# A change to a kernel

A Trainium2 kernel in raw Bass. Each change is traced through the code before it is run; then its result is given, and at the end why.

## The inputs

From the reference program:

~~~python
kernel_name = 'mk_adaln_d1_jaxref_r4_69b49a'
~~~

The reference program's inputs, by name, type and shape:

~~~text
L0_attn_out: float32 [4, 2048, 256]
L0_attn_Ww: float32 [256, 256]
L0_attn_Wr: float32 [256, 256]
L0_attn_decay: float32 [4]
L0_attn_log_alpha: float32 [4]
L0_ffn_w1_w: float32 [1024, 256]
L0_ffn_w1_s: float32 [1024]
L0_ffn_w2_w: float32 [1024, 256]
L0_ffn_w2_s: float32 [1024]
L0_ffn_h1_w: float32 [1024, 1024]
L0_ffn_h1_s: float32 [1024]
L0_ffn_h2_w: float32 [1024, 1024]
L0_ffn_h2_s: float32 [1024]
L0_ffn_w3_w: float32 [256, 1024]
L0_ffn_w3_s: float32 [256]
L0_c: float32 [4, 256]
L0_wmod: float32 [256, 1536]
~~~

## The kernel

This version passes the check below. Parts that the changes do not touch are left out, as marked.

~~~python
from contextlib import ExitStack
import numpy as np
import concourse.bass as bass
from concourse import mybir
F32 = mybir.dt.float32
F32R = mybir.dt.float32r
I32 = mybir.dt.int32
ACT = mybir.ActivationFunctionType
ALU = mybir.AluOpType
AX = mybir.AxisListType
P = 128
B, T, D = 4, 2048, 256
H, DH, C = 4, 64, 64
HID = 1024
KT = D // P
HK = HID // P
NB = 2
NG = B // NB
NP = NB * (H // 2)
STEPS = (T // P) * NG
TOK = NB * P
LEVELS = 6
HB = C // 2
EPS = 1e-5
# ... lines 25 to 28 left out
BLOCKS = BLK_W3 + HK * KT
SLOT = 8
SLOTS = BLOCKS // SLOT
STAGES = 4
EARLY = 2 * STAGES
CO_ID, CO_EYE = 0, P
CO_MASK = CO_EYE + HB
CO_UP = CO_MASK + LEVELS * C
CO_DIST = CO_UP + C
CO_TURN = CO_DIST + 1
CO_ROW = CO_TURN + P
CO_BLK = CO_ROW + P
CO_E = CO_BLK + 2
CO_N = CO_E + 1
def constants():
# ... lines 44 to 46 left out
    c[:, CO_ID:CO_ID + P] = np.eye(P)
    c[:, CO_EYE:CO_EYE + HB] = j % HB == np.arange(HB)[None, :]
    c[:, CO_MASK:CO_MASK + C] = -1.0 * ((j >> 1 == i >> 1) & (j > i))
    for k in range(1, LEVELS - 1):
        c[:, CO_MASK + k * C:CO_MASK + (k + 1) * C] = (
            (j >> (k + 1) == i >> (k + 1)) & ((i >> k) % 2 == 1) & ((j >> k) % 2 == 0))
    k = LEVELS - 1
    c[:, CO_MASK + k * C:CO_MASK + (k + 1) * C] = (j >= HB) & (i < HB)
    c[:, CO_UP:CO_UP + C] = i > j
    c[:, CO_DIST] = np.abs(p[:, 0] - (C - 1))
    c[:, CO_TURN:CO_TURN + P] = (p // C == p.T // C) & (j + j.T == C - 1)
    c[C - 1, CO_ROW:CO_ROW + P] = 1.0
    for k in range(2):
        c[:, CO_BLK + k] = j[:, 0] // HB == k
    c[:, CO_E] = np.e
    return c
def selectors():
    return np.repeat(np.eye(B, dtype=np.float32), P, axis=1)
def half(k):
    return slice(C * k, C * k + C)
def adaln_block(nc, x, wts, wv, wr, wmod, cT, scales, s3, decay, const, sel, out):
    pow_dram = nc.dram_tensor("decay_powers", (H, P), F32, kind="Internal").ap()
    with ExitStack() as ctx:
        def sb(name, shape, dt=F32, c=ctx):
            return c.enter_context(nc.sbuf_tensor(name, [P] + list(shape), dt))
        def sem(name):
            return ctx.enter_context(nc.semaphore(name))
        def sems(name, n):
            return [sem(f"{name}{i}") for i in range(n)]
        duo = [ctx.enter_context(nc.psum_tensor(f"duo{i}", [P, 2, 512], F32)) for i in range(2)]
        solo = [ctx.enter_context(nc.psum_tensor(f"solo{i}", [P, 512], F32)) for i in range(2)]
        mlp = [ctx.enter_context(nc.psum_tensor(f"mlp{i}", [P, 512], F32)) for i in range(2)]
        w_hi = sb("w_hi", [BLOCKS, P], F32R)
        wv_sb = sb("wv_sb", [KT, D])
        wr_sb = sb("wr_sb", [KT, D])
        con = sb("con", [CO_N])
        scale_sb = sb("scale_sb", [4, HK])
        mods = sb("mods", [B, 4, D])
        sa, ca1, ga, gbs = (mods[:, :, k, :] for k in range(4))
        cb1 = sb("cb1", [KT, B])
        sbm = sb("sbm", [KT, B])
        level_mask = sb("level_mask", [LEVELS, 2, H // 2, C])
        intra_mask = sb("intra_mask", [2, NB, H // 2, C])
        head_decay = sb("head_decay", [H // 2, 2, C])
# ... lines 91 to 105 left out
        row_diff = sb("row_diff", [1])
        x_in = sem("x_in")
        decay_in, const_in, c_in, small_in, wst_in = sem("decay_in"), sem("const_in"), sem("c_in"), sem("small_in"), sems("wst_in", STAGES)
        hi_done, diff_done, row_done, gate_done, spread = sem("hi_done"), sem("diff_done"), sem("row_done"), sem("gate_done"), sems("spread", 2)
        exp_ready, gamma_mid, gamma_ready, pow_ready = sem("exp_ready"), sem("gamma_mid"), sem("gamma_ready"), sem("pow_ready")
        pow_turned, pow_row, pow_out, pow_in, pow_full = sem("pow_turned"), sem("pow_row"), sem("pow_out"), sem("pow_in"), sem("pow_full")
        flag_col, flag_row, flag_max, flag_set = sem("flag_col"), sem("flag_row"), sem("flag_max"), sem("flag_set")
        silu_done, mod_full, mod_spread, col_full = sem("silu_done"), sem("mod_full"), sem("mod_spread"), sem("col_full")
        pool_done = sem("pool_done")
        def load_slot(sp, u):
            if u >= STAGES:
                sp.wait_ge(diff_done, u - STAGES + 1)
            sp.dma_start(wst[u % STAGES][:], wts[u]).then_inc(wst_in[u % STAGES], 16)
        def high_part(act, u):
            act.wait_ge(wst_in[u % STAGES], 16 * (u // STAGES + 1))
            act.copy(w_hi[:, SLOT * u:SLOT * (u + 1), :], wst[u % STAGES][:].rearrange("p (b n) -> p b n", n=P)).then_inc(hi_done, 1)
        def differs(dve, u):
            dve.wait_ge(hi_done, u + 1)
            if u > 0:
                dve.wait_ge(diff_done, u)
            dve.scalar_tensor_tensor(diff[:], wst[u % STAGES][:], 1.0,
                                     w_hi[:, SLOT * u:SLOT * (u + 1), :].bitcast(F32).rearrange("p b n -> p (b n)"),
                                     ALU.mult, ALU.not_equal, accum_out=slot_diff[:, u:u + 1]).then_inc(diff_done, 1)
        with ExitStack() as tmp:
# ... lines 130 to 137 left out
            NPAIR = H // 2
# ... lines 139 to 144 left out
            DEC_PAIR, DEC_ALL, DEC_ALPHA = slice(0, NPAIR), slice(NPAIR, NPAIR + H), slice(NPAIR + H, NPAIR + H + NPAIR)
            with nc.Block() as block:
                @block.sync
                def _(sp):
                    sp.dma_start(dec[:], decay).then_inc(decay_in, 16)
                    sp.dma_start(con[:], const).then_inc(const_in, 16)
                    sp.dma_start(xin[:], x[0:NB, 0:P, :].rearrange("b p d -> p b d")).then_inc(x_in, 16)
                    sp.dma_start(wst[0][:], wts[0]).then_inc(wst_in[0], 16)
# ... lines 153 to 179 left out
                def _(pool):
# ... lines 181 to 185 left out
                    pool.wait_ge(pool_done, 3)
                    pool.tensor_tensor(gam[:], con[:, CO_E:CO_E + 1].to_broadcast([P, 2 * NPAIR + H]), edec[:], ALU.pow).then_inc(exp_ready, 1)
                    pool.wait_ge(gamma_ready, 1)
                    pool.tensor_tensor(powers[:], gam[:, DEC_ALL], con[:, CO_DIST:CO_DIST + 1].to_broadcast([P, H]), ALU.pow).then_inc(pow_ready, 1)
                    pool.tensor_tensor(chunk_decay[:], gam[:, DEC_PAIR], chunk_decay[:], ALU.pow)
                    pool.memset(minus_half[:], -0.5)
# ... lines 192 to 196 left out
                def _(dve):
# ... lines 198 to 203 left out
                    def tables():
                        dve.wait_ge(pow_full, 2)
                        near_pow = solo[0][:, 0:H * C].rearrange("p (k n) -> p k n", n=C)
                        for k in range(LEVELS):
                            m = con[:, CO_MASK + k * C:CO_MASK + (k + 1) * C]
                            dve.tensor_tensor(level_mask[:, k].rearrange("p e q n -> p (e q) n"), near_pow, m.unsqueeze(1).to_broadcast([P, H, C]), ALU.mult)
                        up = con[:, CO_UP:CO_UP + C].unsqueeze(1).to_broadcast([P, NPAIR, C])
                        for e in range(2):
                            for b in range(NB):
# ... lines 213 to 249 left out
                        differs(dve, EARLY // 2 + b)
                    for h in range(NPAIR):
                        dve.tensor_scalar(wr_sb[:, h, :], wr_sb[:, h, :], gam[:, NPAIR + H + h:NPAIR + H + h + 1], None, ALU.mult)
                @block.tensor
                def _(pe):
                    pe.wait_ge(pow_ready, 1)
                    pe.transpose(solo[1][0:H, 0:P], powers[:], con[:, CO_ID:CO_ID + P]).then_inc(pow_turned, 1)
                    pe.wait_ge(silu_done, 1)
                    for i, bank in enumerate((duo[0][0:B, 0, :], duo[0][0:B, 1, :], duo[1][0:B, 0, :])):
                        for k in range(KT):
                            mm = pe.matmul(bank, scT[:, k, :], wmod_sb[:, k, 2 * D * i:2 * D * (i + 1)], start=k == 0, stop=k == KT - 1)
                    mm.then_inc(mod_full, 1)
                    for q in range(2 * KT):
                        for k in range(KT):
                            mm = pe.matmul(mlp[0][:, B * q:B * q + B], wmod_sb[:, k, 3 * D + q * P:3 * D + (q + 1) * P],
                                           scT[:, k, :], start=k == 0, stop=k == KT - 1)
                    mm.then_inc(col_full, 1)
                    pe.wait_ge(pow_in, 32)
                    flat = hank[:].rearrange("p h n -> p (h n)")
                    pe.matmul(solo[0][:, 0:H * C], con[:, CO_TURN:CO_TURN + P], flat, start=True, stop=True).then_inc(pow_full, 1)
                    pe.matmul(solo[1][:, 0:H * C], con[:, CO_ROW:CO_ROW + P], flat, start=True, stop=True).then_inc(pow_full, 1)
                    pe.wait_ge(gate_done, 4)
                    for b in range(B):
                        if b >= 2:
                            for i in range(2):
                                pe.wait_ge(spread[i], b - 1)
                        for i in range(2):
                            mm = pe.matmul(duo[b % 2][:, i, :], sel_sb[0:B, b, :], row[0:B, 2 * i:2 * i + 2, :].rearrange("p k d -> p (k d)"),
                                           start=True, stop=True)
                        mm.then_inc(mod_spread, 1)
        main(nc, ctx, sb, sem, sems, locals())
def main(nc, ctx, sb, sem, sems, env):
    (x, wts, out, duo, solo, mlp, w_hi, wv_sb, wr_sb, con, scale_sb, ca1, sa, ga, gbs, cb1, sbm, level_mask, intra_mask,
     head_decay, tail_decay, chunk_decay, minus_half, flag_i, state, rT, xin, last, act_hi, act_lo, slot_diff, any_diff, row_diff) = (env[k] for k in (
        "x", "wts", "out", "duo", "solo", "mlp", "w_hi", "wv_sb", "wr_sb", "con", "scale_sb", "ca1", "sa", "ga", "gbs", "cb1", "sbm",
        "level_mask", "intra_mask", "head_decay", "tail_decay", "chunk_decay", "minus_half", "flag_i", "state", "rT",
        "xin", "last", "act_hi", "act_lo", "slot_diff", "any_diff", "row_diff"))
    x_in, const_in, diff_done, flag_col, flag_row, flag_max, flag_set, load_slot, high_part, differs = (env[k] for k in (
        "x_in", "const_in", "diff_done", "flag_col", "flag_row", "flag_max", "flag_set", "load_slot", "high_part", "differs"))
    ident = con[:, CO_ID:CO_ID + P]
    st1 = sb("st1", [NB, 6])
    mv1 = sb("mv1", [NB, 2])
    ve1 = sb("ve1", [NB])
    rstd1 = sb("rstd1", [NB])
    h = sb("h", [NB, D])
    r = sb("r", [NB, D])
    ss = sb("ss", [NB * H])
    ssm = sb("ssm", [NB * H])
    rinv = sb("rinv", [NB * H])
    gah = sb("gah", [NB, D])
    base = sb("base", [NB, D])
    hT = sb("hT", [KT, NB, P])
    v = sb("v", [NB, D])
    kg = sb("kg", [NP, 2, DH])
    gram = sb("gram", [2, NP, C])
    intra = sb("intra", [2, NP, C])
    rg = sb("rg", [NP, P])
    lv = [sb(f"lv{i}", [2, NP, C]) for i in range(2)]
    near = lv[0][:].rearrange("p e q n -> p (e q) n")
    inv = sb("inv", [2 * NP, HB])
    inv_t = sb("inv_t", [2 * NP, HB])
    invT = sb("invT", [2, NP, C])
    mi = sb("mi", [2 * NP, HB])
    vn = sb("vn", [NP, 2, DH])
    o_state = sb("o_state", [NP, P])
    oT = sb("oT", [NP, P])
    x1 = [sb(f"x1_{i}", [NB, D]) for i in range(2)]
    st2 = sb("st2", [NB, 6])
    mv2 = sb("mv2", [NB, 2])
    ve2 = sb("ve2", [NB])
    rstd2 = sb("rstd2", [NB])
    xn2 = sb("xn2", [NB, D])
    h2 = sb("h2", [KT, NB, P])
    xh = sb("xh", [KT, TOK], F32R)
    xl = sb("xl", [KT, TOK], F32R)
    gate = [sb(f"gate{i}", [TOK]) for i in range(2)]
    full = [sb(f"full{i}", [TOK]) for i in range(2)]
    y = sb("y", [NB, D])
    unused = sb("unused", [1])
    w_full = sb("w_full", [SLOT, P])
    ln1_stats, ln1_mv, ln1_ve, ln1_rstd = sem("ln1_stats"), sem("ln1_mv"), sem("ln1_ve"), sem("ln1_rstd")
    h_mid, h_ready, sq_ready, ss_ready = sem("h_mid"), sem("h_ready"), sem("sq_ready"), sem("ss_ready")
    ss_floor, rinv_ready, r_ready, gah_ready, base_ready = (sem(k) for k in (
        "ss_floor", "rinv_ready", "r_ready", "gah_ready", "base_ready"))
    hT_full, hT_ready, rT_full, rT_carry, rT_ready = (sem(k) for k in ("hT_full", "hT_ready", "rT_full", "rT_carry", "rT_ready"))
    v_full, v_ready, kg_ready = sem("v_full"), sem("v_ready"), sem("kg_ready")
    keys_in, last_in = sem("keys_in"), sem("last_in")
    gram_full, intra_ready, rg_ready = sem("gram_full"), sem("intra_ready"), sem("rg_ready")
    near_ready, gram_ready, silu_loaded = sems("near_ready", 2), sems("gram_ready", 2), sem("silu_loaded")
    inv_sum, inv_ready, inv_t_ready, invT_ready = sem("inv_sum"), sems("inv_ready", LEVELS), sems("inv_t_ready", LEVELS), sem("invT_ready")
    lv_ready, mi_full, mi_ready, upd_full = (sems(k, LEVELS) for k in ("lv_ready", "mi_full", "mi_ready", "upd_full"))
    pred_full, u_ready, vn_full, vn_ready, ds_full, state_ready = (sems(k, 2) for k in (
        "pred_full", "u_ready", "vn_full", "vn_ready", "ds_full", "state_ready"))
    o_state_ready, oT_ready, ao_full, ao_scaled, x1_ready = sem("o_state_ready"), sem("oT_ready"), sem("ao_full"), sem("ao_scaled"), sem("x1_ready")
    ln2_stats, ln2_mv, ln2_ve, ln2_rstd, xn2_ready = (sem(k) for k in (
        "ln2_stats", "ln2_mv", "ln2_ve", "ln2_rstd", "xn2_ready"))
    h2T_full, h2_ready, xh_ready, xl_ready = sem("h2T_full"), sem("h2_ready"), sem("xh_ready"), sem("xl_ready")
    l_full, l_act, l_ready = sems("l_full", 3), sems("l_act", 3), sems("l_ready", 3)
    prod_ready, l1_hi = sem("prod_ready"), sem("l1_hi")
    y_full, y_mid, y_ready = sems("y_full", NB), sems("y_mid", NB), sem("y_ready")
    y_out = sem("y_out")
    w_in = sem("w_in")
    y_half = sems("y_half", NB)
    layers = [(name, m) for name in ("l1", "l2", "l3") for m in range(HK)]
    chain = [(name, k) for k in range(1, LEVELS) for name in ("mi", "upd")]
    chain += [(name, c) for c in range(2) for name in ("pred", "new", "state")] + [("attn_out", 0)]
    mixed = [("start", 0), ("y", 0), ("ln2", 0), ("y", 1), ("values", 0), ("gram", 0), ("keys", 0)]
    next_layer = iter(layers)
    for k, item in enumerate(chain):
        fill = 2 if k < HK // 2 else 0 if item == ("pred", 0) else 1
        mixed += [next(next_layer) for _ in range(fill)] + [item]
    mixed += list(next_layer) + [("norm2", 0)]
    def put_after(item, *new):
        at = mixed.index(item) + 1
        mixed[at:at] = new
    put_after(("l1", 1), ("turn", 0))
    put_after(("upd", 2), ("intra", 0))
    for k in range(1, LEVELS - 1):
        put_after(("upd", k), ("turn", k))
    next_norm = {("turn", 2): "stats", ("turn", 3): "norm", ("turn", 4): "unit"}
    slot_at = {layers[(len(layers) - 4) * i // (SLOTS - EARLY)]: EARLY + i for i in range(SLOTS - EARLY)}
    def walk(part, now_on, pre=None, split=None):
        has_att, has_mlp, has_y, has_next = now_on
        for name, k in mixed:
            if name == "y":
                if has_y:
                    part(name, k)
            elif name in ("l1", "l2", "l3", "ln2"):
                if has_mlp:
                    part(name, k)
                elif has_att and split and (name, k) in slot_at:
                    split(slot_at[name, k])
            elif has_att:
                part(name, k)
            if has_next and pre and (name, k) in next_norm:
                pre(next_norm[name, k])
    ALL = (True, True, True, True)
    def first_step(step):
        step(0, 0, 0, (True, False, False, True))
    def run(eng, step):
        step(1, 1, 0, (True, True, False, True))
        step(2, 0, 1, ALL)
        with eng.Fori(2, STEPS // 2) as i:
            step(2 * i - 1, 1, i - 1, ALL)
            step(2 * i, 0, i, ALL)
        step(STEPS - 1, 1, STEPS // 2 - 1, (True, True, True, False))
        step(STEPS, 0, STEPS // 2, (False, True, True, False))
        step(STEPS + 1, 1, STEPS // 2, (False, False, True, False))
    def after(eng, semaphore, value):
        if not isinstance(value, int) or value > 0:
            eng.wait_ge(semaphore, value)
    def tokens(dram, g, t):
        rows = slice(t * P, (t + 1) * P) if isinstance(t, int) else bass.ds(t * P, P)
        return dram[g * NB:(g + 1) * NB, rows, :].rearrange("b p d -> p b d")
    def pairs(ap):
        return ap.rearrange("p (q n) -> p q n", q=NP)
    def grams(e):
        return duo[1][:, e, 0:NP * (C + 1)].rearrange("p (q n) -> p q n", n=C + 1)
    def nth(n, k):
        return HK * n - (HK - 1 - k)
    blocks = [(q, c, e) for q in range(NP) for c, e in ((0, 0), (1, 1), (0, 1), (1, 0))]
    quarters = [(e, q, c, i) for e in range(2) for q in range(NP) for c in range(2) for i in range(2)]
    def quarter(c, i):
        return slice(C * c + HB * i, C * c + HB * i + HB)
    def of_head(ap):
        return ap.rearrange("p (k n) -> p k n", n=HB)
    pair_of = [(b, hp) for b in range(NB) for hp in range(H // 2)]
    UNITS = 3 * HK + 2 * NB
    unit = {key: u for u, key in enumerate(layers)} | {("y", b): 3 * HK + 2 * b for b in range(NB)}
    def units_done(m, u):
        return UNITS * m - (UNITS - 1 - u)
    with nc.Block() as block:
        @block.sync
        def _(sp):
            def load(parts):
                for dst, blk, count in parts:
                    sp.dma_start(w_full[:, dst:dst + count, :],
                                 wts[blk // SLOT].rearrange("p (b n) -> p b n", n=P)[:, blk % SLOT:blk % SLOT + count, :]).then_inc(w_in, 32 // len(parts))
            def load_layers(m):
                for k in range(HK):
                    if k == 0:
                        after(sp, y_full[NB - 1], m - 1)
                    else:
                        sp.wait_ge(l_full[0], nth(m, k - 1))
                    load([(KT * i, w + KT * k, KT) for i, w in enumerate((BLK_W1, BLK_W2))])
                for i, w in ((1, BLK_H1), (2, BLK_H2)):
                    for k in range(HK):
                        if k == 0:
                            sp.wait_ge(l_full[i - 1], nth(m, HK - 1))
                        else:
                            sp.wait_ge(l_full[i], nth(m, k - 1))
                        load([(0, w + HK * k, HK)])
            def load_last(m):
                for k in range(NB):
                    if k == 0:
                        sp.wait_ge(l_full[2], nth(m, HK - 1))
                    else:
                        sp.wait_ge(y_full[k - 1], m)
                    load([(0, BLK_W3, SLOT)])
                    sp.wait_ge(y_half[k], m)
                    load([(0, BLK_W3 + SLOT, SLOT)])
            def program(general):
                run(sp, lambda *args: step(general, *args))
            kg_rows = kg[:].rearrange("p (b q) e d -> p b (q e d)", b=NB)
            def keys(g):
                sp.dma_start(kg_rows[1:P], r[0:P - 1]).then_inc(keys_in, 16)
                sp.dma_start(kg_rows[0:1], last[g][0:1]).then_inc(keys_in, 16)
            def last_token(n, g):
                sp.wait_ge(kg_ready, n + 1)
                sp.dma_start(last[g][0:1], r[P - 1:P]).then_inc(last_in, 16)
            def step(general, n, g, t, now_on):
# ... lines 461 to 468 left out
                if has_y:
                    if general:
                        load_last(n - 1)
                    sp.wait_ge(y_ready, n - 1)
                    sp.dma_start(tokens(out, g, t - 1), y[:]).then_inc(y_out, 16)
                if has_mlp and general:
                    load_layers(n)
            sp.wait_ge(r_ready, 1)
            keys(0)
            sp.wait_ge(base_ready, 1)
            sp.dma_start(xin[:], tokens(x, 1, 0)).then_inc(x_in, 16)
            last_token(0, 0)
            for u in range(EARLY + STAGES, SLOTS):
                load_slot(sp, u)
            sp.wait_ge(flag_set, 1)
            any_low = sp.value_load(flag_i[0:1, 0:1], min_val=0, max_val=1)
            with sp.If(any_low > 0):
                program(True)
            with sp.Else():
                program(False)
            sp.wait_ge(y_out, 16 * STEPS)
        @block.gpsimd
        def _(pool):
            def rsqrt(dst, src, done):
                pool.tensor_tensor(dst[:], src[:], minus_half[:, 0:src.shape[1]], ALU.pow).then_inc(done, 1)
            def pre(name, nxt):
                if name == "stats":
                    pool.wait_ge(ln1_ve, nxt)
                    rsqrt(rstd1, ve1, ln1_rstd)
                if name == "norm":
                    pool.wait_ge(ss_floor, nxt)
                    rsqrt(rinv, ssm, rinv_ready)
            def residual(g, nxt, now):
                pool.wait_ge(h_ready, nxt)
                pool.tensor_tensor(gah[:], h[:], ga[:, g * NB:(g + 1) * NB, :], ALU.mult).then_inc(gah_ready, 1)
                pool.wait_ge(gah_ready, nxt)
                if now is not None:
                    pool.wait_ge(x1_ready, now)
                pool.tensor_tensor(base[:], xin[:], gah[:], ALU.add).then_inc(base_ready, 1)
            def step(n, g, t, now_on):
                now, has_next = n + 1, now_on[3]
                def part(name, k):
                    if name == "start":
                        pool.wait_ge(rT_ready, now)
                        pool.tensor_tensor(rg[:].rearrange("p (b q) n -> p b q n", b=NB),
                                           rT[g][:, :, 1:P + 1].rearrange("p (b q) n -> p b q n", b=NB),
                                           head_decay[:].rearrange("p q c n -> p q (c n)").unsqueeze(1).to_broadcast([P, NB, H // 2, P]),
                                           ALU.mult).then_inc(rg_ready, 1)
                    if name == "gram" or (name == "mi" and k < LEVELS - 1):
                        level = k + 1
                        if level == 2:
                            pool.wait_ge(inv_sum, now)
                        if level >= 3:
                            pool.wait_ge(mi_full[level - 2], now)
                        for e in range(2):
                            if level == 1:
                                pool.wait_ge(gram_ready[e], now)
                            ins = pool.tensor_tensor(lv[level % 2][:, e].rearrange("p (b q) n -> p b (q n)", b=NB),
                                                     gram[:, e].rearrange("p (b q) n -> p b (q n)", b=NB),
                                                     level_mask[:, level, e].rearrange("p q n -> p (q n)").unsqueeze(1).to_broadcast([P, NB, P]), ALU.mult)
                        ins.then_inc(lv_ready[level], 1)
                    if name == "attn_out":
                        pool.wait_ge(ln2_ve, now)
                        rsqrt(rstd2, ve2, ln2_rstd)
                        if has_next:
                            residual(1 - g, n + 2, now)
                walk(part, now_on, lambda name: pre(name, n + 2))
            pre("stats", 1)
            pre("norm", 1)
            residual(0, 1, None)
            first_step(step)
            run(pool, step)
        @block.scalar
        def _(act):
            def step(n, g, t, now_on):
                now = n + 1
                def part(name, k):
                    if name == "start":
                        act.wait_ge(hT_full, now)
                        act.copy(hT[:].rearrange("p k b n -> p (k b n)"), duo[0][:, 0, :]).then_inc(hT_ready, 1)
                    if name == "values":
                        act.wait_ge(v_full, now)
                        act.copy(v[:].rearrange("p b n -> p (b n)"), solo[0][:]).then_inc(v_ready, 1)
                    if name == "gram":
                        act.wait_ge(gram_full, now)
                        for e in range(2):
                            if e == 1:
                                act.wait_ge(near_ready[0], now)
                            act.copy(gram[:, e], grams(e)[:, :, 0:C]).then_inc(gram_ready[e], 1)
                    if name == "mi":
                        act.wait_ge(mi_full[k], now)
                        act.copy(mi[:].rearrange("p k n -> p (k n)"), duo[0][:, 0, 0:2 * NP * HB]).then_inc(mi_ready[k], 1)
                    if name == "turn" and k == LEVELS - 2:
                        act.wait_ge(inv_t_ready[k], now)
                        for i in range(2):
                            act.activation(invT[:].rearrange("p e q n -> p (e q) n")[:, :, HB * i:HB * (i + 1)], inv_t[:],
                                           ACT.Identity, scale=con[:, CO_BLK + i:CO_BLK + i + 1])
                    if name == "upd" and k == LEVELS - 1:
                        act.wait_ge(upd_full[k], now)
                        for c in range(2):
                            ins = act.activation(invT[quarter(c, 0)].rearrange("p e q n -> p (e q) n")[:, :, HB:C],
                                                 of_head(duo[0][quarter(c, 0), 1, 0:2 * NP * HB]), ACT.Copy, scale=-1.0)
                        ins.then_inc(invT_ready, 1)
                    if name == "new":
                        act.wait_ge(vn_full[k], now)
                        act.copy(vn[half(k)].rearrange("p q e n -> p (q e n)"), solo[1][half(k), :]).then_inc(vn_ready[k], 1)
                    if name == "state" and k == 1:
                        act.wait_ge(ds_full[1], now)
                        act.copy(o_state[:].rearrange("p q n -> p (q n)"), duo[0][:, 1, :]).then_inc(o_state_ready, 1)
                    if name == "ln2":
                        act.wait_ge(h2T_full, n)
                        for kt in range(KT):
                            for b in range(NB):
                                ins = act.activation(h2[:, kt, b, :], solo[1][:, (kt * NB + b) * P:(kt * NB + b + 1) * P], ACT.Identity,
                                                     bias=sbm[:, kt, (1 - g) * NB + b:(1 - g) * NB + b + 1],
                                                     scale=cb1[:, kt, (1 - g) * NB + b:(1 - g) * NB + b + 1])
                        ins.then_inc(h2_ready, 1)
                    if name == "norm2":
                        after(act, silu_loaded, n)
                        act.activation(unused[:], con[:, CO_E:CO_E + 1], ACT.Silu).then_inc(silu_loaded, 1)
                    if name == "l1":
                        act.wait_ge(l_full[0], nth(n, k))
                        if k >= 2:
                            act.wait_ge(prod_ready, nth(n, k - 2))
                        act.activation(gate[k % 2][:], mlp[k % 2][:, 0:TOK], ACT.Silu,
                                       scale=scale_sb[:, 0, k:k + 1]).then_inc(l_act[0], 1)
                        for j in ([k - 1] if k > 0 else []) + ([k] if k == HK - 1 else []):
                            act.wait_ge(prod_ready, nth(n, j))
                            act.copy(act_hi[0][:, j, :], full[j % 2][:]).then_inc(l1_hi, 1)
                    if name in ("l2", "l3"):
                        layer = 1 if name == "l2" else 2
                        act.wait_ge(l_full[layer], nth(n, k))
                        if k >= 2:
                            act.wait_ge(l_ready[layer], nth(n, k - 2))
                        else:
                            act.wait_ge(l_ready[layer - 1], nth(n, HK - 2 + k))
                        s = scale_sb[:, layer + 1, k:k + 1]
                        act.activation(full[k % 2][:], mlp[k % 2][:, 0:TOK], ACT.Gelu, scale=s)
                        act.activation(act_hi[layer % 2][:, k, :], mlp[k % 2][:, 0:TOK], ACT.Gelu, scale=s).then_inc(l_act[layer], 1)
                walk(part, now_on, split=lambda slot: high_part(act, slot))
            first_step(step)
            run(act, step)
        @block.vector
        def _(dve):
            def norm_stats(src, st, mv, ve, count, stats_done, mv_done, ve_done):
                for b in range(NB):
                    ins = dve.bn_stats(st[:, b, :], src[:, b, :])
                ins.then_inc(stats_done, 1)
                dve.wait_ge(const_in, 16)
                dve.wait_ge(stats_done, count)
                for b in range(NB):
                    ins = dve.bn_aggr(mv[:, b, :], st[:, b, :])
                ins.then_inc(mv_done, 1)
                dve.wait_ge(mv_done, count)
                dve.tensor_scalar(ve[:], mv[:, :, 1], EPS, None, ALU.add).then_inc(ve_done, 1)
            def pre(name, g, nxt):
                if name == "stats":
                    dve.wait_ge(x_in, 16 * nxt)
                    norm_stats(xin, st1, mv1, ve1, nxt, ln1_stats, ln1_mv, ln1_ve)
                if name == "norm":
                    dve.wait_ge(ln1_rstd, nxt)
                    after(dve, base_ready, nxt - 1)
                    for b in range(NB):
                        ins = dve.scalar_tensor_tensor(h[:, b, :], xin[:, b, :], mv1[:, b, 0:1], ca1[:, g * NB + b, :], ALU.subtract, ALU.mult)
                    ins.then_inc(h_mid, 1)
                    dve.wait_ge(h_mid, nxt)
                    for b in range(NB):
                        ins = dve.scalar_tensor_tensor(h[:, b, :], h[:, b, :], rstd1[:, b:b + 1], sa[:, g * NB + b, :], ALU.mult, ALU.add)
                    ins.then_inc(h_ready, 1)
                    dve.wait_ge(h_ready, nxt)
                    after(dve, last_in, 16 * (nxt - 1))
                    dve.tensor_tensor(r[:], h[:], h[:], ALU.mult).then_inc(sq_ready, 1)
                    dve.wait_ge(sq_ready, nxt)
                    dve.tensor_reduce(ss[:], r[:].rearrange("p b (h d) -> p (b h) d", h=H), AX.X, ALU.add).then_inc(ss_ready, 1)
                    dve.wait_ge(ss_ready, nxt)
                    dve.tensor_scalar(ssm[:], ss[:], 1e-24, None, ALU.max).then_inc(ss_floor, 1)
                if name == "unit":
                    dve.wait_ge(rinv_ready, nxt)
                    dve.tensor_tensor(r[:].rearrange("p b (h d) -> p (b h) d", h=H), h[:].rearrange("p b (h d) -> p (b h) d", h=H),
                                      rinv[:].unsqueeze(2).to_broadcast([P, NB * H, DH]), ALU.mult).then_inc(r_ready, 1)
            def step(n, g, t, now_on):
                now = n + 1
                def low_part(layer, k):
                    dve.tensor_tensor(act_lo[layer % 2][:, k, :], full[k % 2][:], act_hi[layer % 2][:, k, :].bitcast(F32),
                                      ALU.subtract).then_inc(l_ready[layer], 1)
                def part(name, k):
                    if name == "start":
                        dve.wait_ge(rT_full, now)
# ... lines 657 to 664 left out
                    if name == "gram":
# ... lines 666 to 672 left out
                        dve.wait_ge(near_ready[1], now)
                        dve.tensor_tensor(inv[:], near[:, :, 0:HB], near[:, :, HB:C], ALU.add).then_inc(inv_sum, 1)
                        dve.wait_ge(inv_sum, now)
                        dve.tensor_tensor(inv[:], inv[:], con[:, CO_EYE:CO_EYE + HB].unsqueeze(1).to_broadcast([P, 2 * NP, HB]), ALU.add).then_inc(inv_ready[0], 1)
                    if name == "upd" and k < LEVELS - 1:
                        dve.wait_ge(upd_full[k], now)
                        dve.tensor_tensor(inv[:], inv[:], of_head(duo[0][:, 1, 0:2 * NP * HB]), ALU.subtract).then_inc(inv_ready[k], 1)
                    if name == "turn":
                        dve.wait_ge(inv_ready[k], now)
                        dve.transpose(inv_t[:].rearrange("p k n -> p (k n)"), inv[:].rearrange("p k n -> p (k n)")).then_inc(inv_t_ready[k], 1)
                    if name == "intra":
                        dve.wait_ge(gram_ready[1], now)
                        for e in range(2):
                            ins = dve.tensor_tensor(intra[:, e], grams(e)[:, :, 1:C + 1], intra_mask[:, e].rearrange("p b q n -> p (b q) n"), ALU.mult)
                        ins.then_inc(intra_ready, 1)
                    if name == "pred":
                        if k == 0:
                            dve.wait_ge(v_ready, now)
# ... lines 691 to 693 left out
                    if name == "state":
# ... lines 695 to 697 left out
                        for q in range(H // 2):
                            ins = dve.scalar_tensor_tensor(s[:, q], s[:, q], chunk_decay[:, q:q + 1], ds[:, q], ALU.mult, ALU.add)
                        ins.then_inc(state_ready[k], 1)
                        if k == 1:
                            dve.wait_ge(o_state_ready, now)
# ... lines 703 to 714 left out
                    if name == "norm2":
                        dve.wait_ge(ln2_rstd, now)
                        for b in range(NB):
                            ins = dve.tensor_scalar(xn2[:, b, :], x1[g][:, b, :], mv2[:, b, 0:1], rstd2[:, b:b + 1], ALU.subtract, ALU.mult)
                        ins.then_inc(xn2_ready, 1)
                    if name == "ln2":
                        dve.wait_ge(h2_ready, n)
# ... lines 722 to 725 left out
                    if name == "l1":
# ... lines 727 to 730 left out
                        dve.scalar_tensor_tensor(full[k % 2][:], up, s, gate[k % 2][:], ALU.mult, ALU.mult).then_inc(prod_ready, 1)
                        for j in ([k - 1] if k > 0 else []) + ([k] if k == HK - 1 else []):
                            dve.wait_ge(l1_hi, nth(n, j))
                            low_part(0, j)
                    if name in ("l2", "l3"):
                        layer = 1 if name == "l2" else 2
                        dve.wait_ge(l_act[layer], nth(n, k))
                        low_part(layer, k)
                    if name == "y":
# ... lines 740 to 744 left out
                        dve.wait_ge(y_mid[k], m)
                        ins = dve.tensor_tensor(y[:, k, :], y[:, k, :], x1[g][:, k, :], ALU.add)
                        if k == NB - 1:
                            ins.then_inc(y_ready, 1)
                walk(part, now_on, lambda name: pre(name, 1 - g, n + 2), lambda slot: differs(dve, slot))
            for name in ("stats", "norm", "unit"):
# ... lines 751 to 760 left out
        def _(pe):
            def program(general):
                run(pe, lambda *args: step(general, *args))
            def step(general, n, g, t, now_on):
                now = n + 1
                def weights_in(m, u):
                    pe.wait_ge(w_in, 32 * units_done(m, u))
                def product(dst, w, parts, is_first, is_last):
                    for i, part in enumerate(parts):
                        general_ops = (w[1], part.bitcast(F32)) if general else (w[0], part)
                        mm = pe.matmul(dst, *general_ops, start=is_first and i == 0, stop=is_last and i == 1)
                    return mm
                def layer(name, k):
# ... lines 774 to 789 left out
                    if name in ("l2", "l3"):
                        i = 1 if name == "l2" else 2
                        hi, lo = act_hi[(i - 1) % 2], act_lo[(i - 1) % 2]
                        w = (BLK_H1 if i == 1 else BLK_H2) + HK * k
                        if k < 2:
                            pe.wait_ge(prod_ready if i == 1 else l_act[i - 1], nth(n, HK - 2 + k))
                        if k >= 2:
                            pe.wait_ge(l_act[i], nth(n, k - 2))
# ... lines 798 to 804 left out
                def last_layer(k):
# ... lines 806 to 810 left out
                    for j in range(HK):
                        if k == 0:
                            pe.wait_ge(l_ready[2], nth(m, j))
                        u, first = unit["y", k] + j // (HK // 2), KT * (j % (HK // 2))
                        if general and first == 0:
                            weights_in(m, u)
                        w3 = w_hi[:, BLK_W3 + KT * j:BLK_W3 + KT * (j + 1), :].rearrange("p a n -> p (a n)")
                        w3_full = w_full[:, first:first + KT, :].rearrange("p a n -> p (a n)")
                        for i, part in enumerate((hi, lo)):
                            ops = (part[:, j, rows].bitcast(F32), w3_full) if general else (part[:, j, rows], w3)
                            mm = pe.matmul(mlp[k][:, 0:D], *ops, start=j == 0 and i == 0, stop=j == HK - 1 and i == 1)
                        if general and j == HK // 2 - 1:
                            mm.then_inc(y_half[k], 1)
                    mm.then_inc(y_full[k], 1)
                def part(name, k):
# ... lines 826 to 845 left out
                    if name == "gram":
# ... lines 847 to 851 left out
                        mm.then_inc(gram_full, 1)
                    if name == "mi":
                        pe.wait_ge(const_in, 16)
                        pe.wait_ge(lv_ready[k], now)
                        pe.wait_ge(inv_ready[k - 1] if k < LEVELS - 1 else inv_t_ready[k - 1], now)
                        for e, q, c, i in quarters:
                            if k < LEVELS - 1:
                                rows = quarter(c, i)
                                mm = pe.matmul(of_head(duo[0][rows, 0, 0:2 * NP * HB])[:, e * NP + q, :], lv[k % 2][rows, e, q, HB * i:HB * (i + 1)],
                                               inv[rows, e * NP + q, :], start=True, stop=True)
                            elif i == 1:
                                mm = pe.matmul(of_head(duo[0][quarter(c, 0), 0, 0:2 * NP * HB])[:, e * NP + q, :], lv[k % 2][quarter(c, 1), e, q, 0:HB],
                                               inv_t[quarter(c, 1), e * NP + q, :], start=True, stop=True)
                        mm.then_inc(mi_full[k], 1)
                    if name == "upd":
                        pe.wait_ge(const_in, 16)
                        if k < LEVELS - 1:
                            pe.wait_ge(inv_t_ready[k - 1], now)
                        pe.wait_ge(mi_ready[k], now)
                        left = inv_t if k < LEVELS - 1 else inv
                        for e, q, c, i in quarters:
                            rows = quarter(c, i)
                            if k < LEVELS - 1 or i == 0:
                                mm = pe.matmul(of_head(duo[0][rows, 1, 0:2 * NP * HB])[:, e * NP + q, :], left[rows, e * NP + q, :],
                                               mi[rows, e * NP + q, :], start=True, stop=True)
                        mm.then_inc(upd_full[k], 1)
                    if name == "pred":
                        pe.wait_ge(const_in, 16)
                        if k == 0:
                            pe.wait_ge(intra_ready, now)
                        else:
                            pe.wait_ge(state_ready[0], now)
                        for q in range(NP):
# ... lines 885 to 888 left out
                    if name == "new":
# ... lines 890 to 893 left out
                        for q, (b, hp) in enumerate(pair_of):
                            for e in range(2):
                                hd = hp * 2 + e
                                mm = pe.matmul(solo[1][half(k), q * P + DH * e:q * P + DH * e + DH], invT[half(k), e, q, :],
                                               v[half(k), b, hd * DH:(hd + 1) * DH], start=True, stop=True)
                        mm.then_inc(vn_full[k], 1)
# ... lines 900 to 936 left out
INPUTS = ("x", "wts", "wv", "wr", "wmod", "cT", "scales", "s3", "decay", "const", "sel")
def kernel(**inputs):
# ... lines 939 to 941 left out
    def turned(w):
        o, i = w.shape
        return w.reshape(o // P, P, i // P, P).transpose(3, 0, 2, 1).reshape(P, -1, P)
# ... lines 945 to 964 left out
    aps = [nc.dram_tensor(f"in_{k}", arrays[k].shape, F32, kind="ExternalInput").ap() for k in INPUTS]
    out = nc.dram_tensor("out_y", (B, T, D), F32, kind="ExternalOutput").ap()
# ... lines 967 to 970 left out
~~~

## The check

Each version is built for the chip and then run in the instruction-level simulator with its race detector on. The run must end, and the outputs must be finite and agree with the reference within bounds. A version can fail by a data race, a semaphore race, a deadlock, NaN or inf, wrong values, a read of memory that it has not written, or a refusal by the build. The simulator fills memory that was never written with NaN and refuses most reads of bytes that still belong to an earlier tile. The race detector takes semaphore waits and drains, with what follows from them, as order. Queue order serves between TensorE's matmuls and transposes, except in the row-tile case below; on another engine it does not order a compute instruction's write after an earlier compute instruction's read, whatever the distance. It also counts as data races, when nothing orders them, two engines on one PSUM bank and 32-partition quadrant, reads included; two matmuls from different row tiles of one tiling mode into one bank and quadrant; and two Pool instructions in which different Q7 cores both read or both write the same 16 partitions, the cores being counted from each operand's start partition. A wait on an engine's compute instruction covers its earlier compute instructions. Most reads of SBUF or PSUM bytes last written under another tensor's name are refused, padding included.

## Change 1, to the kernel above

~~~diff
--- before.py
+++ after.py
@@ -337,6 +337,7 @@
     gram_full, intra_ready, rg_ready = sem("gram_full"), sem("intra_ready"), sem("rg_ready")
     near_ready, gram_ready, silu_loaded = sems("near_ready", 2), sems("gram_ready", 2), sem("silu_loaded")
     inv_sum, inv_ready, inv_t_ready, invT_ready = sem("inv_sum"), sems("inv_ready", LEVELS), sems("inv_t_ready", LEVELS), sem("invT_ready")
+    diag_ready = sem("diag_ready")
     lv_ready, mi_full, mi_ready, upd_full = (sems(k, LEVELS) for k in ("lv_ready", "mi_full", "mi_ready", "upd_full"))
     pred_full, u_ready, vn_full, vn_ready, ds_full, state_ready = (sems(k, 2) for k in (
         "pred_full", "u_ready", "vn_full", "vn_ready", "ds_full", "state_ready"))
@@ -354,9 +355,10 @@
     chain = [(name, k) for k in range(1, LEVELS) for name in ("mi", "upd")]
     chain += [(name, c) for c in range(2) for name in ("pred", "new", "state")] + [("attn_out", 0)]
     mixed = [("start", 0), ("y", 0), ("ln2", 0), ("y", 1), ("values", 0), ("gram", 0), ("keys", 0)]
+    FILL = {("mi", 1): 3, ("upd", 1): 1, ("mi", 2): 2, ("upd", 2): 2, ("pred", 0): 0}
     next_layer = iter(layers)
     for k, item in enumerate(chain):
-        fill = 2 if k < HK // 2 else 0 if item == ("pred", 0) else 1
+        fill = FILL.get(item, 1)
         mixed += [next(next_layer) for _ in range(fill)] + [item]
     mixed += list(next_layer) + [("norm2", 0)]
     def put_after(item, *new):
@@ -558,12 +560,13 @@
                     if name == "mi":
                         act.wait_ge(mi_full[k], now)
                         act.copy(mi[:].rearrange("p k n -> p (k n)"), duo[0][:, 0, 0:2 * NP * HB]).then_inc(mi_ready[k], 1)
-                    if name == "turn" and k == LEVELS - 2:
-                        act.wait_ge(inv_t_ready[k], now)
+                    if name == "upd" and k == LEVELS - 1:
+                        act.wait_ge(inv_t_ready[k - 1], now)
                         for i in range(2):
-                            act.activation(invT[:].rearrange("p e q n -> p (e q) n")[:, :, HB * i:HB * (i + 1)], inv_t[:],
-                                           ACT.Identity, scale=con[:, CO_BLK + i:CO_BLK + i + 1])
-                    if name == "upd" and k == LEVELS - 1:
+                            ins = act.activation(invT[:].rearrange("p e q n -> p (e q) n")[:, :, HB * i:HB * (i + 1)], inv_t[:],
+                                                 ACT.Identity, scale=con[:, CO_BLK + i:CO_BLK + i + 1])
+                        ins.then_inc(diag_ready, 1)
+                        act.wait_ge(diag_ready, now)
                         act.wait_ge(upd_full[k], now)
                         for c in range(2):
                             ins = act.activation(invT[quarter(c, 0)].rearrange("p e q n -> p (e q) n")[:, :, HB:C],
~~~

### Trace

1. The hunks, in order.
 - Hunk 1 adds one semaphore, `diag_ready`.
 - Hunk 2 replaces the fill formula by the table `FILL`, which alters the order of `mixed`.
 - Hunk 3 (ScalarE) deletes the `turn`, `k == LEVELS - 2` branch. Its two `invT` writes from `inv_t` move into `upd`, `k == LEVELS - 1`, with `then_inc(diag_ready, 1)` and a self-wait before `upd_full`.

2. Hunk 1: do the semaphores fit? The Trainium skill's overview gives 256 per NeuronCore. The printed declarations come to 33 in `adaln_block` (4 of them `wst_in`, 2 `spread`) and 115 in `main`, where the LEVELS-sized groups hold 36. That is 148, and 149 with the new one. That is below the 256 on the core, of which some are reserved.

3. Hunk 2: does the layer iterator run short, or does its tail change? `chain` has 10 + 6 + 1 = 17 items. The old fill gave 2 to each of the first four, 0 to `("pred", 0)` and 1 to the other 12, so 20. The new one gives 3 + 1 + 2 + 2 + 0 + 12 = 20. Both leave four of the 24 layers for `list(next_layer)`.
 Old order: l1 0, l1 1, mi 1, l1 2, l1 3, upd 1, l1 4, l1 5, mi 2, l1 6, l1 7, upd 2.
 New order: l1 0, l1 1, l1 2, mi 1, l1 3, upd 1, l1 4, l1 5, mi 2, l1 6, l1 7, upd 2.
 The only difference is that l1 2 and mi 1 trade places. `put_after(("l1", 1), ("turn", 0))` puts turn 0 between l1 1 and l1 2, so turn 0 still precedes mi 1.

4. Which engines see the exchange? VectorE has no `mi` part, so its order (turn 0, l1 2, l1 3, upd 1) is unchanged. Pool has no `l1` part, so its order is unchanged. SP does not walk `mixed`. Only TensorE and ScalarE change.

5. Can the exchange deadlock? ScalarE at l1 2 waits for `l_full[0]` of l1 2, for `prod_ready` of l1 0, and then, in the `j` loop, for `prod_ready` of l1 1. VectorE raises those at l1 0 and l1 1, ahead of its l1 2. VectorE at l1 2 needs ScalarE's l1 2 `gate` and then `l1_hi` for j = 1, which ScalarE raises within l1 2 itself. None of this needs `mi_full[1]` or `mi_ready[1]`. TensorE's own l1 lines are partly left out; their waits are not guessed at. In the other direction, TensorE's mi 1 waits for `lv_ready[1]` and `inv_ready[0]`, both raised by gram-stage parts ahead of l1 0. ScalarE's mi 1 waits only for `mi_full[1]`. No cycle closes through the exchanged pair.

6. The general path: does SP's weight loading depend on the place of mi 1? `load_layers` waits `l_full[0]` for the previous k and raises `w_in` in layer order, which is still l1 0 to l1 7. SP waits on no `mi` semaphore in those lines. The count `units_done(m, u)` uses `layers`, not `mixed`, so its values are unchanged.

7. Buffers around the exchange. ScalarE's l1 2 writes `gate[0]` after `prod_ready` of l1 0, which ends its reader. It copies `full[1]` into `act_hi[0][:, 1, :]`; VectorE rewrites `full[1]` only at l1 3, after waiting for `l1_hi` of 1 in its l1 2. TensorE's mi 1 writes `duo[0]` bank 0, while l1 uses the `mlp` banks that ScalarE reads, so the neighbours share no bank. `mi` is written by ScalarE as before.

8. Step 0 has no MLP, and `slot_at` can put a weight split at l1 2. `high_part` and `differs` use that slot's `wst_in` and `hi_done`; both engines visit slots in unchanged layer order, and SP issues its remaining loads before `program`. No new dependence on mi 1 arises.

9. Hunk 3, the source: does `inv_t` still hold turn 4's result at upd 5? VectorE writes `inv_t` only in `turn`, for k = 0 to 4; the last sits after upd 4. The next write is turn 0 of the following step. ScalarE waits `inv_t_ready[k - 1]` with k = 5, that is index 4, value `now`: the same semaphore and value as the deleted wait.

10. Could next step's turn 0 overwrite `inv_t` while ScalarE, now later, still reads it? VectorE's turn 0 itself waits only for `inv_ready[0]`. Earlier in its queue, though, `state` with k = 1 holds `dve.wait_ge(o_state_ready, now)`. ScalarE raises that in `state` 1, after upd 5, and a wait on an engine's compute instruction covers its earlier compute instructions. The delayed reads therefore finish before the overwrite.

11. Hunk 3, the destination: the two activations write all 128 partitions of `invT`, columns 0:32 and 32:64. The later `ACT.Copy` overwrites columns 32:64 of `quarter(c, 0)`, so this is a write after a write on ScalarE. The old code got its order round through `mi_ready[5]` and `upd_full[5]`; that route no longer covers the moved writes. `diag_ready` is on the second activation, and `act.wait_ge(diag_ready, now)` stands before the copies, so both writes are complete.
 Which value survives? The order remains diagonal first, then the negated corner, so the zeros from `CO_BLK` do not replace the corner.

12. Counts of `diag_ready`: one increment per attention step by ScalarE alone. Step 0 waits for 1, step 1 for 2, a middle step n = 2i - 1 for 2i, the last attention step n = STEPS - 1 for STEPS. Steps STEPS and STEPS + 1 have `has_att` False and do neither. No other increment can meet the wait.

13. Earlier readers of `invT` are TensorE's `new` matmuls of the previous step; ScalarE waited for `vn_full[1]` in that step, before the moved writes. This step's readers come after the corner copies. The wait lines of `new` on TensorE are left out; `invT_ready` remains on the last copy and covers the diagonal writes too.

14. What did the deleted early wait protect besides? ScalarE's mi 5 copy overwrites `mi`, which upd 4 read. It waits `mi_full[5]`, issued by TensorE after upd 4, which covers that read. TensorE's mi 5 waits `inv_t_ready[4]`, which VectorE raises after its upd 4 read of `duo[0]` bank 1. Through `mi_ready[5]` that order reaches TensorE's upd 5 write to that bank.

15. Does the moved block stall a cycle? `inv_t_ready[4]` is already implied by mi 5, and `diag_ready` follows two issued activations. TensorE's upd 5 needs `mi_ready[5]`, raised earlier on ScalarE, so `upd_full[5]` arrives. The operands are the former SBUF ones with the same [P, 1] scale pointer, so legality is unchanged.

16. Weighing: no fault was found. The riskiest new access is the late ScalarE read of `inv_t` against next step's transpose, closed by VectorE's `o_state_ready` wait; the overwrite of `invT` is closed by `diag_ready`. The left-out l1 lines on TensorE leave a small doubt. The forecast is that the version passes.

Verdict before the run: it passes the check (chance of passing: 94 in 100).

### Result

The version passed the check.

## Why change 1 passed

A near version failed with a data race:

~~~text
RaceCondition: Single-core race (core 0)
WRITE(invT) without proper synchronization with prior op WRITE(invT) which is Activation instruction #41, but this WRITE is only synchronized with Activation instructions through #39.
Prior Instruction I-1124 : ACT Activation out=[dt.float32@invT_set+32:[[512, 128], [64, 8], [1, 32]]] in=[dt.float32@inv_t_set:[[256, 128], [1, 256]], 0, dt.float32@con_set+866:[[868, 128], [1, 1]], 0] func=ActivationFunctionType.Identity 
Current Instruction I-1126 : ACT Activation wait:S[upd_full5]>=1 out=[dt.float32@invT_set+32:[[512, 32], [64, 8], [1, 32]]] in=[dt.float32@duo0_set+512:[[1024, 32], [1, 256]], 0, -1, 0] func=ActivationFunctionType.Copy 
~~~

From that version to this one:

~~~diff
--- before.py
+++ after.py
@@ -338,4 +338,5 @@
     near_ready, gram_ready, silu_loaded = sems("near_ready", 2), sems("gram_ready", 2), sem("silu_loaded")
     inv_sum, inv_ready, inv_t_ready, invT_ready = sem("inv_sum"), sems("inv_ready", LEVELS), sems("inv_t_ready", LEVELS), sem("invT_ready")
+    diag_ready = sem("diag_ready")
     lv_ready, mi_full, mi_ready, upd_full = (sems(k, LEVELS) for k in ("lv_ready", "mi_full", "mi_ready", "upd_full"))
     pred_full, u_ready, vn_full, vn_ready, ds_full, state_ready = (sems(k, 2) for k in (
@@ -355,5 +356,5 @@
     chain += [(name, c) for c in range(2) for name in ("pred", "new", "state")] + [("attn_out", 0)]
     mixed = [("start", 0), ("y", 0), ("ln2", 0), ("y", 1), ("values", 0), ("gram", 0), ("keys", 0)]
-    FILL = {("mi", 1): 2, ("upd", 1): 2, ("mi", 2): 2, ("upd", 2): 2, ("pred", 0): 0}
+    FILL = {("mi", 1): 3, ("upd", 1): 1, ("mi", 2): 2, ("upd", 2): 2, ("pred", 0): 0}
     next_layer = iter(layers)
     for k, item in enumerate(chain):
@@ -563,6 +564,8 @@
                         act.wait_ge(inv_t_ready[k - 1], now)
                         for i in range(2):
-                            act.activation(invT[:].rearrange("p e q n -> p (e q) n")[:, :, HB * i:HB * (i + 1)], inv_t[:],
-                                           ACT.Identity, scale=con[:, CO_BLK + i:CO_BLK + i + 1])
+                            ins = act.activation(invT[:].rearrange("p e q n -> p (e q) n")[:, :, HB * i:HB * (i + 1)], inv_t[:],
+                                                 ACT.Identity, scale=con[:, CO_BLK + i:CO_BLK + i + 1])
+                        ins.then_inc(diag_ready, 1)
+                        act.wait_ge(diag_ready, now)
                         act.wait_ge(upd_full[k], now)
                         for c in range(2):
~~~

The easiest place to break was the overwrite in `invT`. ScalarE's second moved activation writes columns 32 to 63 of every partition; the `ACT.Copy` writes that follow put the negated corner into those columns of `quarter(c, 0)`.

In the kernel before the change, the activations stood in `turn`, ahead of `mi` 5 in the ScalarE queue. `mi_ready[5]`, TensorE's `upd` 5 and `upd_full[5]` then ordered them before the copies. The moved writes come after the `mi_ready[5]` increment, so that route no longer covers them.

The near version had only the `upd_full` wait there. Its message names I-1124, the `Identity` write at `invT_set+32`, and I-1126, the `Copy` into the same columns, synchronized only through instruction #39 while the prior write is #41. The passing version puts `ins.then_inc(diag_ready, 1)` on the second activation and `act.wait_ge(diag_ready, now)` before the copies.

The deciding rule is the check's: waits and drains are order, and queue order does not serve for this pair on ScalarE. The message applies it. The Trainium skill calls the ScalarE queue strict FIFO, but a chip's behaviour without the wait is not settled.

The trace in hindsight. The forecast was right. Step 11 decided it: it named the write after write, the lost route through `mi_ready[5]` and `upd_full[5]`, and the `diag_ready` wait that replaces it, which is the near version's fault. The recount gives 33 + 115 + 1 = 149 semaphores, 20 filled layers in both orders, and `diag_ready` values 1, 2, 2i and STEPS.

Step 4's claim about VectorE, step 5 on TensorE's `l1` waits and step 13 on `new` rested partly on left-out lines. The pass settles those doubts for the simulator only.

To carry over. When ScalarE writes are moved later past the instruction whose increment carried their order to an overlapping write, check that a wait that covers them or an explicit drain stands between the two writes, since the race detector does not take ScalarE queue order for that.
